# A change to a kernel

A Trainium2 kernel in Tile. Each change is traced through the code before it is run; then its result is given, and at the end why.

## The inputs

From the reference program:

~~~python
kernel_name = 'mk_cond_resid_d2_seqx_r8_4ef627'
~~~

The reference program's inputs, by name, type and shape:

~~~text
x: float32 [64, 32, 512]
itok_B_0_15: int32 [64]
itok_Bx16_0_63: int32 [64, 16]
itok_B_207_1644: int32 [64]
L0_cond_weights: float32 [16, 32, 32]
L1_cond_Wq: float32 [4096, 512]
L1_cond_Wk: float32 [1024, 512]
L1_cond_Wv: float32 [1024, 512]
L1_cond_Wo: float32 [512, 4096]
L1_cond_q_norm_w: float32 [128]
L1_cond_k_norm_w: float32 [128]
L1_cond_k_cache: float32 [64, 32, 8, 128]
L1_cond_v_cache: float32 [64, 32, 8, 128]
~~~

## The kernel

This version passes the check below. Parts that the changes do not touch are left out, as marked.

~~~python
import math
from collections import defaultdict
from contextlib import ExitStack
import numpy as np
import concourse.bass as bass
import concourse.tile as tile
from concourse import mybir
from concourse.masks import make_identity
from concourse._compat import with_exitstack
F32 = mybir.dt.float32
I32 = mybir.dt.int32
AF = mybir.ActivationFunctionType
ALU = mybir.AluOpType
AX = mybir.AxisListType
PSUM = bass.MemoryType.PSUM
DRAM = bass.MemoryType.DRAM
P = 128
B, S, HID = 64, 32, 512
D, HQ, HK = 128, 32, 8
# ... lines 20 to 22 left out
LK = L + S
NCOND = 16
BT = P // S
NT = B // BT
NHH = 2
GH = HK // NHH
QH = GH * REP
KC = HID // P
# ... lines 31 to 43 left out
SLABS = 1
# ... lines 45 to 48 left out
TRIG = 2
DEN_LOW, DEN_HIGH = 1e-15, 1e15
@with_exitstack
def cond_resid_paged_attention_kernel(
    ctx: ExitStack,
    tc: tile.TileContext,
    x: bass.AP,
    cond: bass.AP,
    lens: bass.AP,
    lens_row: bass.AP,
    pages: bass.AP,
    pages_v: bass.AP,
    w_cond: bass.AP,
    wq: bass.AP,
    wk: bass.AP,
    wv: bass.AP,
    wo: bass.AP,
    qn_w: bass.AP,
    kn_w: bass.AP,
    kt: bass.AP,
    vc: bass.AP,
    inv_freq: bass.AP,
    out: bass.AP,
):
    nc = tc.nc
    HD = D // 2
    const = ctx.enter_context(tc.tile_pool(name="const", bufs=1))
    dram = ctx.enter_context(tc.tile_pool(name="dram", bufs=1, space=DRAM))
    whole = ExitStack()
    whole.enter_context(tc.manual_schedule(engines={mybir.EngineType.SP, mybir.EngineType.PE}))
# ... lines 79 to 82 left out
    freq = const.tile([P, HD], F32, tag="freq", name="freq")
# ... lines 84 to 89 left out
    ident = const.tile([P, P], F32, tag="ident", name="ident")
    make_identity(nc, ident)
    row_i = const.tile([P, 1], I32, tag="row_i", name="row_i")
    nc.vector.tensor_scalar(row_i, part_i, S - 1, None, ALU.bitwise_and)
    row = const.tile([P, 1], F32, tag="row", name="row")
    nc.vector.tensor_copy(row, row_i)
    bds = [const.tile([P, P], F32, tag=f"bd{i}", name=f"bd{i}") for i in range(2)]
    for bd in bds:
# ... lines 98 to 104 left out
    half_pi = const.tile([P, 1], F32, tag="half_pi", name="half_pi")
# ... lines 106 to 108 left out
    def positions():
        nc.vector.memset(half_pi, math.pi / 2)
# ... lines 111 to 113 left out
    def reduced(t0, tmp):
        t1 = t0 + TRIG
        n = TRIG * HD
        ang, turns, red = (tmp[:, i, :] for i in range(3))
        nc.vector.tensor_tensor(
            ang.rearrange("p (t f) -> p t f", f=HD),
            freq.unsqueeze(1).to_broadcast([P, TRIG, HD]),
            pos[:, t0:t1].unsqueeze(2).to_broadcast([P, TRIG, HD]),
            ALU.mult,
        )
        nc.vector.tensor_scalar(turns, ang, 1.0 / TWO_PI, ROUND, ALU.mult, ALU.add)
        nc.vector.tensor_scalar(turns, turns, ROUND, None, ALU.subtract)
        nc.vector.scalar_tensor_tensor(red, turns, -C1, ang, ALU.mult, ALU.add)
        nc.vector.scalar_tensor_tensor(red, turns, -C2, red, ALU.mult, ALU.add)
        nc.vector.scalar_tensor_tensor(red, turns, -C3, red, ALU.mult, ALU.add)
        nc.vector.tensor_scalar(red, red, PI_IN, -PI_IN, ALU.min, ALU.max)
    def sines(trig, tmp):
        _, turns, red = (tmp[:, i, :] for i in range(3))
        nc.scalar.activation(trig[:, 1, :, :].rearrange("p t f -> p (t f)"), red, AF.Sin)
        nc.scalar.activation(turns, red, AF.Abs)
        nc.scalar.activation(
            trig[:, 0, :, :].rearrange("p t f -> p (t f)"),
            turns,
            AF.Sin,
            bias=half_pi,
            scale=-1.0,
        )
# ... lines 141 to 153 left out
    x1t_d = [
        dram.tile([P, KC * P], F32, tag=f"x1t_d{t}", name=f"x1t_d{t}") for t in range(NT)
    ]
    x1_d = [
        dram.tile([S, KC, BT, P], F32, tag=f"x1_d{t}", name=f"x1_d{t}") for t in range(NT)
# ... lines 159 to 169 left out
    def run(exact):
        with ExitStack() as pools:
            steps_of(exact, pools)
    def steps_of(exact, pools):
        def pool(name, bufs, **kw):
            return pools.enter_context(
                tc.tile_pool(name=f"{name}_{int(exact)}", bufs=bufs, **kw)
            )
        wpool = pool("weights", 1)
        kv = pool("kv", 1 if exact else 2)
        act = pool("act", 2)
        work = pool("work", 2)
        small = pool("small", 4)
        if exact:
# ... lines 184 to 191 left out
        uid = f"x{int(exact)}"
# ... lines 193 to 199 left out
        if exact:
# ... lines 201 to 203 left out
        wt = {}
        def load_w(kind, hh, g=0, part=slice(0, 4), eng=nc.sync):
            if kind == "q":
                src = wq[:, (hh * QH + g * REP) * D : (hh * QH + (g + 1) * REP) * D]
            elif kind == "o":
# ... lines 209 to 211 left out
            if part.start == 0:
                wt[kind, hh, g] = wpool.tile(
                    [P, 4, 512], F32, tag=f"w{kind}{g}", name=f"w{kind}{g}_{hh}_{uid}"
                )
            t = wt[kind, hh, g]
            if kind == "o" and not exact:
                src = src.rearrange("(h j p) e -> h p j e", h=REP, p=S)
                for h in range(part.start, part.stop):
                    nc.sync.dma_start(t[h * S : (h + 1) * S, :, :], src[h])
                return
            eng.dma_start(t[:, part, :], src.rearrange("(c p) e -> p c e", p=P)[:, part, :])
        def load_parts(which, hh, at):
            if 0 <= at < 2 * len(which):
                kind, g = which[at // 2]
                load_w(kind, hh, g, slice(at % 2 * 2, at % 2 * 2 + 2))
        outputs = [("o", g) for g in range(GH)]
        def conditions(t, kind):
            _, number = nc.values_load_multi_w_load_instructions(
                cond_row[:, t, :],
                engines=[kind],
                min_val=0,
                max_val=NCOND - 1,
                skip_runtime_bounds_check_because="a batch's condition is one of those there are",
            )
            return number
        def load_cond_weights(t, eng=nc.sync, kind=mybir.EngineType.SP):
            number = conditions(t, kind)
            for i in range(BT):
                blk = slice(i * S, (i + 1) * S)
                eng.dma_start(
                    bds[t % 2][blk, blk],
                    w_cond.rearrange("(n s) e -> n s e", s=S)[bass.ds(number[i], 1)].rearrange(
                        "o s e -> (o s) e"
                    ),
                )
        last_k = []
        def page_numbers(b):
            with ExitStack() as order:
                if exact and last_k:
                    order.enter_context(tc.issue_after(last_k[0]))
                _, page = nc.values_load_multi_w_load_instructions(
                    pages_sb[b : b + 1, :],
                    engines=[mybir.EngineType.SP],
                    min_val=0,
                    max_val=PAGES - 1,
                    skip_runtime_bounds_check_because="a block table names pages of the cache",
# ... lines 258 to 260 left out
        def load_k(hh, b, half):
# ... lines 262 to 264 left out
            k_raw = kv.tile(
                [P, HP, GH, PSIZE], F32, tag="k_t", name=f"k_t_{hh}_{b}_{half}_{uid}", bufs=3
            )
            for j in range(HP):
                nc.sync.dma_start(
                    k_raw[:, j, :, :].rearrange("p g r -> p (g r)"),
                    kt[hh, bass.ds(page[half * HP + j], 1)].rearrange("o d e -> (o d) e"),
                )
            return k_raw
        def load_all(hh, b):
            k_raw = kv.tile([P, NPP, GH, PSIZE], F32, tag="k_all", name=f"k_t_{hh}_{b}_{uid}")
            page = page_numbers(b)
            for j in range(NPP):
                nc.sync.dma_start(
                    k_raw[:, j, :, :].rearrange("p g r -> p (g r)"),
                    kt[hh, bass.ds(page[j], 1)].rearrange("o d e -> (o d) e"),
                )
                r, c = j % BT * PSIZE, j // BT
                ins = nc.sync.dma_start(
                    v_ring[r : r + PSIZE, c, :, 0:D],
                    vc.rearrange("(p r h) (g d) -> p h r g d", r=PSIZE, h=NHH, g=GH)[
                        bass.ds(page[j], 1), hh
# ... lines 287 to 291 left out
        def fetch(n, c, **place):
            place = place or {"tag": "raw", "bufs": RAW}
# ... lines 294 to 296 left out
            raw = work.tile([P, GH, D], F32, name=f"raw_{b}_{c}_{uid}", **place)
            nc.gpsimd.indirect_dma_start(
# ... lines 299 to 301 left out
                in_offset=bass.IndirectOffsetOnAxis(
# ... lines 303 to 306 left out
        def fill_v(b, c, raw):
# ... lines 308 to 310 left out
            if c % 2 == 0:
                both = slice(c, c + 2)
# ... lines 313 to 321 left out
        def x1_a(st):
            if st.pair is None:
                tag = "sums" if st.n and not exact else "acc"
                st.acc = work.tile([P, HID], F32, tag=tag, name=f"acc_{st.name}", bufs=2)
            else:
                i = st.n % 2
                if i == 0:
                    st.pair.read = work.tile(
                        [P, 2, HID], F32, tag="os", name=f"read_{st.name}", bufs=1
                    )
                st.acc = st.pair.read[:, i]
            src = acc_d[st.t] if st.hh else x[st.t * P : (st.t + 1) * P, :]
            nc.sync.dma_start(st.acc, src)
        def x1_t(st):
            if st.hh:
                st.x1t = work.tile([P, KC, P], F32, tag="x1t", name=f"x1t_{st.name}", bufs=1)
                nc.sync.dma_start(st.x1t.rearrange("p c q -> p (c q)"), x1t_d[st.t])
        def x1_c(st):
            if st.hh:
                return
            pm = ps_p.tile([P, KC, P], F32, tag="pp", name=f"pmix_{st.name}")
            bd = bds[st.t % 2]
            if exact:
                flat = pm.rearrange("p c q -> p (c q)")
                nc.tensor.matmul(flat, bd, st.acc, start=True, stop=True)
                nc.vector.tensor_tensor(st.acc, flat, st.acc, ALU.add)
                return
            for c in range(KC):
                nc.tensor.matmul(
                    pm[:, c, :],
                    st.acc[:, c * P : (c + 1) * P],
                    bd,
                    start=c == 0,
                    stop=c == KC - 1,
                    skip_group_check=True,
                )
            x1_copy(st, pm)
        def x1_copy(st, pm):
            if st.pair is None:
                st.x1t = work.tile(
# ... lines 362 to 368 stand in the diff
                return
            if exact:
                pm = ps_p.tile([P, KC, P], F32, tag="pp", name=f"px1t_{st.name}")
                for c in range(KC):
                    nc.tensor.transpose(pm[:, c, :], st.acc[:, c * P : (c + 1) * P], ident)
                x1_copy(st, pm)
                return
            nc.vector.transpose(
                st.acc.rearrange("p (j d) -> p j d", d=S),
                st.x1t.rearrange("p c (b s) -> p (c b) s", s=S),
            )
        def with_own(t):
            bd = bds[t % 2]
# ... lines 382 to 388 stand in the diff
                    st.acc[k * S : (k + 1) * S].rearrange("s (j d) -> s j d", d=S),
                )
        trigs = {}
        def new_trig(t0):
            trig = spare.get(("trig", t0))
            if trig is None:
                trig = work.tile(
                    [P, 2, TRIG, HD], F32, tag="trig", name=f"trig{t0}_{uid}", bufs=1
                )
            trigs[t0 // TRIG] = trig
            return trigs[t0 // TRIG]
        def rot_tile(st, kind):
            table = work.tile([P, 2, 2, HD], F32, tag="rot", name=f"rot_{kind}_{st.name}", bufs=4)
            st.rot[kind] = table
            return table
        def rot_tables(st, kinds=("q", "k")):
            trig = trigs[st.t // TRIG]
            c, s = trig[:, 0, st.t % TRIG, :], trig[:, 1, st.t % TRIG, :]
            for kind in kinds:
                w, table = norm_w[kind], rot_tile(st, kind)
                w1, w2 = w[:, 0:HD], w[:, HD:D]
                nc.gpsimd.tensor_tensor(table[:, 0, 0, :], w1, c, ALU.mult)
                nc.gpsimd.tensor_tensor(table[:, 0, 1, :], w2, c, ALU.mult)
                nc.vector.scalar_tensor_tensor(
                    table[:, 1, 0, :], w2, -1.0, s, ALU.mult, ALU.mult
                )
                nc.gpsimd.tensor_tensor(table[:, 1, 1, :], w1, s, ALU.mult)
        def keep_rot(st, kind, eng=nc.sync):
            eng.dma_start(rot_d[st.t, kind], st.rot[kind].rearrange("p a e f -> p (a e f)"))
        def load_rot(st, kind):
            nc.sync.dma_start(rot_tile(st, kind).rearrange("p a e f -> p (a e f)"), rot_d[st.t, kind])
        def project(st, w, name):
            pp = ps_p.tile([P, 512], F32, tag="pp", name=name)
            for c in range(KC):
                nc.tensor.matmul(
                    pp, st.x1t[:, c, :], w[:, c, :], start=(c == 0), stop=(c == KC - 1)
                )
            return pp
        def squares(pp, name):
            sq = work.tile([P, 4, D], F32, tag="w2", name=f"sq_{name}", bufs=1)
            ms = small.tile([P, 4], F32, tag="ms", name=f"ms_{name}")
            for h in range(4):
                nc.scalar.activation(
                    sq[:, h, :],
                    pp[:, h * D : (h + 1) * D],
# ... lines 434 to 437 left out
            rs = small.tile([P, 4], F32, tag="rs", name=f"rs_{name}")
            nc.gpsimd.tensor_scalar(ms, ms, EPS, None, ALU.add)
            nc.gpsimd.tensor_tensor(rs, ms, minus_half, ALU.pow)
            return rs
        def norm_rope(st, pp, name, kind, rs, to=None):
            cw, sw = st.rot[kind][:, 0], st.rot[kind][:, 1]
            p4 = pp.rearrange("p (h e f) -> p h e f", h=4, e=2)
            r = work.tile([P, 4, 2, HD], F32, tag="w1", name=f"rope_{name}", bufs=1)
            nc.vector.tensor_tensor(
                r.rearrange("p h e f -> p h (e f)"),
                pp.rearrange("p (h d) -> p h d", h=4),
# ... lines 449 to 451 left out
            u = work.tile([P, 4, 2, HD], F32, tag="w2", name=f"ropeu_{name}", bufs=1)
            for e in range(2):
                nc.vector.tensor_tensor(
                    u[:, :, e, :],
                    p4[:, :, 1 - e, :],
                    sw[:, e, :].unsqueeze(1).to_broadcast([P, 4, HD]),
# ... lines 458 to 461 left out
            def scaled():
                nc.vector.tensor_tensor(
                    rd if to is None else to,
                    rd,
                    rs.unsqueeze(2).to_broadcast([P, 4, D]),
# ... lines 467 to 470 left out
        def transposed(rd, name):
            pt = ps_p.tile([P, 4, P], F32, tag="pp", name=f"pt_{name}")
            for h in range(4):
                nc.tensor.transpose(pt[:, h, :], rd[:, h, :], ident)
            return pt
        def columns(st, bt):
            return q_ring[:, bt if exact else (st.n * BT + bt) % (BT + 1)]
        kept, in_slots = [], []
        def turn_rows(st, i, rd):
            tag = "pn" if norm_at[0] else "slab"
            part = work.tile([P, 4, P], F32, tag=tag, name=f"rows{i}_{st.name}", bufs=1)
# ... lines 482 to 486 left out
        def spread(st, bt):
            src = heads_d[st.n].rearrange("k (b d) i c -> b k d (i c)", b=BT)[bt]
            to = columns(st, bt).rearrange("p i c -> p (i c)")
            for k in range(4):
                eng = nc.gpsimd if st is steps[-1] else nc.sync
                eng.dma_start(to[k * S : (k + 1) * S], src[k])
        def by_tensor(st):
            return st.n < 2 or exact
        EARLY = {0: "z", 1: "u2", 2: "sums", 3: "os"}
        outputs_due, squared = [], []
        def finish(st, i, pp, name, kind):
            outputs_due.append((st, i, pp, name, kind))
            while outputs_due and (st.pair is None or not in_slots):
                square_next()
                norm_next()
                norm_end()
        def square_next():
            if outputs_due and not squared:
                _, _, pp, name, _ = outputs_due[0]
                squared.append(squares(pp, name))
        begun, norm_at = [], [None]
        def norm_next():
            if squared:
                st, i, pp, name, kind = outputs_due.pop(0)
                begun.append(normed(st, i, pp, name, kind, squared.pop()))
# ... lines 512 to 514 left out
        def normed(st, i, pp, name, kind, rs):
            if not by_tensor(st):
                scaled = norm_rope(st, pp, name, kind, rs)
                return lambda: turn_rows(st, i, scaled())
            if exact:
                to = rows[:, :, i, :]
            else:
                tag = EARLY.get(i, "slab")
                to = work.tile(
# ... lines 524 to 527 left out
                    bufs={"slab": SLABS, "sums": 2}.get(tag, 1),
                )
            st.rows[i] = to
            return norm_rope(st, pp, name, kind, rs, to)
        def to_columns(st, i, copy=nc.scalar.copy):
            pt = transposed(st.rows[i], f"{i}_{st.name}")
            p4 = pt.rearrange("p h (b s) -> p b h s", b=BT)
            first = 0 if exact else st.n * BT % (BT + 1)
            n = min(BT, BT + 1 - first)
            to = q_ring[:, :, i, :].rearrange("p b (h s) -> p b h s", h=4)
            copy(to[:, first : first + n], p4[:, 0:n])
            if n < BT:
                copy(to[:, 0 : BT - n], p4[:, n:BT])
        def k_a(st):
            name = f"k_{st.name}"
            finish(st, GH, project(st, wt["k", st.hh, 0], f"pp_{name}"), name, "k")
# ... lines 544 to 547 left out
        def v_product(st):
            return project(st, wt["v", st.hh, 0], f"pp_v_{st.name}")
# ... lines 550 to 552 left out
        def v_copy(st, pp):
            nc.scalar.copy(new_v(st), pp.rearrange("p (g d) -> p g d", g=GH))
        def q_a(st, g):
            name = f"q_{st.name}_{g}"
            finish(st, g, project(st, wt["q", st.hh, g], f"pp_{name}"), name, "q")
        def q_b(st, g):
            to_columns(st, g)
        SETS = [(("q", 0), ("q", 1)), (("q", 2), ("q", 3)), (("k", 0), ("v", 0))]
# ... lines 561 to 568 left out
        def pair_x(pair):
            pair.x = early.rearrange("p (i c q) -> p i c q", i=7, c=2)
            for i, st in enumerate(pair.both):
                st.x1t = pair.x[:, 2 * i : 2 * i + 2].rearrange("p a c q -> p (a c) q")
        def load_x(st):
            nc.sync.dma_start(st.x1t.rearrange("p c q -> p (c q)"), x1t_d[st.t])
        def sums_x(pair, which=(0, 1)):
# ... lines 576 to 582 left out
        def halves(hh, k):
            w0, w1 = (wt[kind, hh, g] for kind, g in SETS[k])
            flat = lambda w, i: w[:, 2 * i : 2 * i + 2, :].rearrange("p c e -> p (c e)")
            return flat(w0, 0), flat(w0, 1), flat(w1, 0), flat(w1, 1)
        def sums_tile(name):
            return work.tile([P, 2 * 512], F32, tag="sums", name=name, bufs=2)
# ... lines 589 to 591 left out
        def products(pair, k):
# ... lines 593 to 607 left out
            def bank(what):
                return ps_p.tile([P, 512], F32, tag="pp", name=f"{what}_{name}")
            def temp(what):
                return work.tile([P, 512], F32, tag=what, name=f"{what}_{name}", bufs=1)
            def add(to, a, b):
                nc.vector.tensor_tensor(to, a, b, ALU.add)
            def done(st, e, src):
                kind, g = e
                finish(st, g if kind == "q" else GH, src, f"{kind}{g}_{st.name}", kind)
# ... lines 617 to 640 left out
            def p5():
                t["c"] = bank("pc")
                product(t["c"], S1, w(T1), True)
                if values_too:
                    add(new_v(s1), p4(t["u3"]), p4(t["c"]))
                else:
                    t["u3"] = temp("u3")
                    add(t["u3"], t["c"], t["z"])
# ... lines 649 to 655 left out
            def p7():
                product(t["b"], S3, t[3])
                if values_too:
                    t["u3"] = temp("u3")
                    add(t["u3"], t["b"], t["z"])
                else:
                    add(t["u3"], t["b"], t["u3"])
                    done(s1, e1, t["u3"])
# ... lines 664 to 671 left out
        def out_proj(st, part, halfway=None):
            if part.start == 0:
                st.po = ps_p.tile([P, HID], F32, tag="pp", name=f"pout_{st.name}")
            for i in range(part.start, part.stop):
                if halfway and i == 3 * QH // 4:
                    halfway()
                nc.tensor.matmul(
                    st.po,
                    st.ot[:, i, :],
                    wt["o", st.hh, i // 4][:, i % 4, :],
# ... lines 682 to 684 left out
            if part.stop == QH:
                nc.vector.tensor_tensor(st.acc, st.po, st.acc, ALU.add)
                if exact or st is steps[-1]:
                    store(st)
        def w_out(hh, what, i, n):
            lo, hi = slice(0, HID // 2), slice(HID // 2, HID)
# ... lines 691 to 694 left out
            return wt["o", hh, i // REP][:, i % REP : i % REP + n, cols]
        def shift_o(hh, g, op=ALU.subtract):
            t = wt["o", hh, g]
            lo, hi = t[:, :, 0 : HID // 2], t[:, :, HID // 2 : HID]
            nc.vector.tensor_tensor(hi, hi, lo, op)
        class Both:
# ... lines 701 to 703 left out
            def bank(self, what):
                return ps_p.tile([P, 2, HID // 2], F32, tag="pp", name=f"{what}_{self.name}")
# ... lines 706 to 720 left out
            def add(self, st, k, a):
                to = st.acc[:, k * (HID // 2) : (k + 1) * (HID // 2)]
                nc.vector.tensor_tensor(to, a, to, ALU.add)
            def first(self, e):
# ... lines 725 to 741 left out
            def sums(self, k):
# ... lines 743 to 745 left out
                if k == 0:
                    self.x1 = work.tile(
                        [P, QH // 2, P], F32, tag="os", name=f"os_{self.name}", bufs=1
                    )
                    nc.vector.tensor_tensor(self.x1, a21, a22, ALU.add)
                elif k == 1:
# ... lines 752 to 769 left out
            def t23(self, j):
                t = work.tile([P, 2, 2, HID // 2], F32, tag="sums", name=f"ts{j}_{self.name}", bufs=2)
# ... lines 772 to 807 left out
            def plan(self, n):
                for slot, e in zip(range(3, 11), range(8)):
                    later_of(n, slot, lambda e=e: self.first(e))
                n += 1
                self.t = {}
                for k in range(3):
                    at(n, 1 + k, lambda k=k: self.sums(k))
                for slot, e in zip((3, 4, 6, 7), range(4)):
                    later_of(n, slot, lambda e=e: self.p53(e))
                at(n, 8, lambda: self.t23(0))
                for j in range(4):
                    if j:
                        later_of(n, 9 + j, lambda j=j: self.p4_of(j - 1))
                    later_of(n, 9 + j, lambda j=j: self.p67(j))
                    later_of(n, 9 + j, lambda j=j: self.t4(j))
                    if j < 3:
                        later_of(n, 9 + j, lambda j=j: self.t23(j + 1))
                later_of(n, 13, lambda: self.p4_of(3), self.last)
        def store(st):
            nc.sync.dma_start(
                out[st.t * P : (st.t + 1) * P, :] if st.hh else acc_d[st.t], st.acc
            )
        def reload(st):
            st.acc = work.tile([P, HID], F32, tag="acc", name=f"res_{st.name}", bufs=2)
            if st.hh:
# ... lines 833 to 839 stand in the diff
        def new_ot(st):
            st.ot = act.tile([P, QH, P], F32, tag="ot", name=f"ot_{st.name}", bufs=2)
        class Batch:
            def __init__(self, st, bt):
                self.st, self.bt = st, bt
                self.n = st.n * BT + bt
                self.name = f"{st.name}_{bt}"
                self.b = st.t * BT + bt
                self.k_raw, self.k, self.pr, self.po = [], {}, {}, {}
                if exact:
                    self.k_raw = load_all(st.hh, self.b)
                self.v_t = v_ring
            def load_half(self):
                self.k_raw.append(load_k(self.st.hh, self.b, len(self.k_raw)))
            def fill(self, c):
                fill_v(self.b, c, raws.pop((self.n, c)))
        def part_of(ba, j):
            if ba.n == NHH * NT * BT - 1:
                return j // 2 * 2, j % 2
            return j % 2 * 2, j // 2
        def queries(ba, g):
            return columns(ba.st, ba.bt)[:, g, :]
        def head_keys(ba, j, eng=None):
            k = spare.get(("kh", ba.n, j))
            if k is None:
                k = work.tile([P, L], F32, tag="kh", name=f"kh_{ba.name}_{j}", bufs=KH)
            g, half = part_of(ba, j)
            to = k.rearrange("p (i j r) -> p i j r", i=2, r=PSIZE)
            src = ba.k_raw[half][:, :, g : g + 2, :].rearrange("p j i r -> p i j r")
            if eng is nc.scalar:
                nc.scalar.copy(to, src)
            else:
                nc.vector.tensor_copy(to, src)
            ba.k[j] = k.rearrange("p (i c k) -> p i c k", i=2, k=P)
        def scores(ba, j):
# ... lines 875 to 886 left out
            if pr is None:
                pr = work.tile([P, VC * P], F32, tag="pr", name=f"pr_{ba.name}_{j}", bufs=2)
            pr = pr.rearrange("p (c i q) -> p c i q", c=2, i=2)
            nc.scalar.activation(pr, ps, AF.Exp, scale=SCALE)
            ba.pr[j] = pr
        def new_scores(st):
            ps = ps_p.tile([P, GH, P], F32, tag="pp", name=f"psn_{st.name}")
            for g in range(GH):
                for bt in range(BT):
                    own = slice(bt * S, (bt + 1) * S)
                    nc.tensor.matmul(
                        ps[own, g, :],
                        columns(st, bt)[:, GH, g * S : (g + 1) * S],
# ... lines 900 to 903 left out
            st.pn = work.tile([P, GH, P], F32, tag="pn", name=f"pn_{st.name}", bufs=1)
            nc.scalar.activation(st.pn, ps, AF.Exp, scale=SCALE)
        def new_values(st, g0):
            if g0 == 0:
                st.nv = work.tile(
                    [P, BT, GH, D + 1], F32, tag="nv", name=f"nv_{st.name}", bufs=1
                )
            pv = [
                ps_p.tile([P, 2, D + 1], F32, tag="pp", name=f"pnv_{st.name}_{g0}_{bt}")
                for bt in range(BT)
            ]
            for i in range(2):
                for bt in range(BT):
                    own = slice(bt * S, (bt + 1) * S)
# ... lines 918 to 924 left out
            for bt in range(BT):
                last["act"] = nc.scalar.copy(st.nv[:, bt, g0 : g0 + 2, :], pv[bt]).ins
        def values(ba, j):
            g, half = part_of(ba, j)
            if half == 0:
                ba.po[g] = ps_o.tile([P, 2, D + 1], F32, tag="po", name=f"po_{ba.name}_{j}")
            for c in range(2):
                for i in range(2):
                    nc.tensor.matmul(
                        ba.po[g][:, i, :],
                        ba.pr[j][:, c, i, :],
                        ba.v_t[:, 2 * half + c, g + i, :],
                        start=(half == 0 and c == 0 and i == 0),
                        stop=(half == 1 and c == 1),
                        skip_group_check=True,
                    )
            if half:
                both = slice(g, g + 2)
                t = ba.st.nv[:, ba.bt, both, :]
                nc.vector.tensor_tensor(t, ba.po[g], t, ALU.add)
                rd = rden[:, ba.b, both]
                nc.vector.reciprocal(rd, t[:, :, D])
                nc.vector.tensor_tensor(
                    t[:, :, 0:D],
                    t[:, :, 0:D],
                    rd.unsqueeze(2).to_broadcast([P, 2, D]),
                    ALU.mult,
                )
        def turn(ba, heads=slice(0, GH)):
            nc.vector.transpose(
                ba.st.ot[
                    :, heads.start * REP : heads.stop * REP, ba.bt * S : (ba.bt + 1) * S
                ].rearrange("p (g j) s -> p g j s", j=REP),
                ba.st.nv[:, ba.bt, heads, 0:D].rearrange("p g (j d) -> p g j d", d=S),
            )
        def exact_batch(ba, key_no):
            st, bt = ba.st, ba.bt
            vn_b = kv.tile([S, GH, D + 1], F32, tag="vn_b", name=f"vn_b_{ba.name}")
            nc.scalar.dma_start(vn_b, st.vn[bt * S : (bt + 1) * S, :, :])
# ... lines 964 to 967 left out
            for g in range(GH):
# ... lines 969 to 974 left out
                nc.tensor.matmul(
                    ps[:, L:LK],
                    q,
                    columns(st, bt)[:, GH, g * S : (g + 1) * S],
# ... lines 979 to 981 left out
                p = work.tile([P, LK], F32, tag="sm", name=f"sm_{name}")
                nm = small.tile([P, 1], F32, tag="nm", name=f"nm_{name}")
# ... lines 984 to 986 left out
                den = small.tile([P, 1], F32, tag="den", name=f"den_{name}")
                nc.scalar.activation(p, p, AF.Exp, bias=nm, scale=-1.0, accum_out=den)
                rd = small.tile([P, 1], F32, tag="rd", name=f"rd_{name}")
# ... lines 990 to 992 left out
                for c in range(VC):
                    nc.tensor.transpose(pt[:, c, :], p[:, c * P : (c + 1) * P], ident)
                po = ps_o.tile([P, 2, P], F32, tag="po", name=f"po_{name}")
                nc.tensor.transpose(po[0:S, 1, :], p[:, L:LK], ident)
                pts = work.tile([P, VC + 1, P], F32, tag="pts", name=f"pts_{name}")
                nc.scalar.copy(pts[:, 0:VC, :], pt)
                nc.scalar.copy(pts[0:S, VC, :], po[0:S, 1, :])
# ... lines 1000 to 1004 left out
                nc.tensor.matmul(
                    o, vn_b[:, g, 0:D], pts[0:S, VC, :], start=False, stop=True
                )
                nc.vector.tensor_copy(
                    st.ot[:, g * REP : (g + 1) * REP, bt * S : (bt + 1) * S],
# ... lines 1010 to 1013 left out
        if not exact:
            nc.scalar.dma_start(freq, inv_freq.partition_broadcast(P))
            nc.scalar.dma_start(cond_row, cond.rearrange("(i s) t -> s t i", s=S)[0:1])
# ... lines 1017 to 1019 left out
        if exact:
# ... lines 1021 to 1023 left out
            key_no_i = work.tile([P, LK], I32, tag="sm", name="key_no_i")
# ... lines 1025 to 1027 left out
            for st in steps:
# ... lines 1029 to 1033 left out
                        load_w("o", st.hh, g)
                if not st.hh:
                    load_cond_weights(st.t)
                x1_a(st)
                x1_t(st)
                x1_c(st)
                x1_b(st)
                if st.t % TRIG == 0:
                    tmp = work.tile([P, 3, TRIG * HD], F32, tag="w1", name=f"ang_{st.name}", bufs=1)
                    reduced(st.t, tmp)
                    sines(new_trig(st.t), tmp)
                rot_tables(st)
                k_a(st)
                k_b(st)
                v_a(st)
                for g in range(GH):
                    q_a(st, g)
                    q_b(st, g)
                new_ot(st)
                for bt in range(BT):
                    exact_batch(Batch(st, bt), key_no)
                out_proj(st, slice(0, QH))
            return
        first, second = steps[0:2]
        x1_a(first)
# ... lines 1059 to 1064 stand in the diff
        early = work.tile([P, 7 * 2 * P], F32, tag="x", name="early", bufs=1)
        spare["kh", 0, GH - 1], spare["pr", 0, 1] = early[:, 0:512], early[:, 512:1024]
        spare["trig", TRIG] = early[:, 1024:1280].rearrange("p (a t f) -> p a t f", a=2, t=TRIG)
        pages_at = early[:, 1280 : 1280 + B * VC].bitcast(I32)
        nc.scalar.dma_start(pages_at, pages_v)
        lens_at = early[:, 1280 + B * VC : 1280 + B * VC + B].bitcast(I32)
        nc.scalar.dma_start(lens_at, lens_row.partition_broadcast(P))
        load_w("q", 0, 2, eng=nc.gpsimd)
        batch = Batch(first, 0)
# ... lines 1074 to 1100 stand in the diff
        sines(new_trig(0), trig)
        rot_tables(first)
# ... lines 1103 to 1114 stand in the diff
        fetch(0, 2)
# ... lines 1116 to 1160 stand in the diff
        new_scores(first)
        scores(later, 0)
        new_values(first, 0)
        values(batch, 2)
        values(batch, 1)
        new_values(first, 2)
        for c in (0, 1):
            later.fill(c)
            fetch(1 + (c + RAW) // VC, (c + RAW) % VC)
        head_keys(later, 2)
        head_keys(later, 3)
        in_slots.append(True)
        pairs = [Pair(m) for m in range(2, NHH * NT // 2)]
        for pair in pairs:
            pair_x(pair)
        plan, ahead, after_plan = (defaultdict(list) for _ in range(3))
        def at(n, slot, *work_of):
            plan[n, slot].extend(work_of)
        def later_of(n, slot, *work_of):
            after_plan[n, slot].extend(work_of)
        def classic(st, n, v_at):
            at(n, 2, lambda: rot_tables(st))
            at(n, 3, lambda: k_a(st))
            for kind in "qk":
                at(n, 3, lambda kind=kind: keep_rot(st, kind, nc.gpsimd))
            for g in range(GH):
                at(n, 4 + g, lambda g=g: q_a(st, g))
            at(n, v_at, lambda: v_a(st))
        def input_of(st, n, load, weights, mix, turned_at):
            at(weights[0], weights[1], lambda: load_cond_weights(st.t))
            if load:
                at(load[0], load[1], lambda: x1_a(st))
            at(n, mix - 1, lambda: with_own(st.t))
            at(n, mix, lambda: x1_c(st))
            at(n, turned_at, lambda: x1_b(st), lambda: kept.append(lambda: keep_x1(st)))
        def set_of(pair, k, n, slots):
            pieces = products(pair, k)
            for slot, names in slots.items():
                for name in names.split():
                    at(n, slot, pieces[name])
        def spread_of(st, n, slots):
            for bt, slot in enumerate(slots):
                at(n, slot, lambda bt=bt: spread(st, bt))
        def angles_of(m, n, slot, until):
            tmp = []
            def angles():
                tmp.append(work.tile([P, 3, TRIG * HD], F32, tag="w1", name=f"ang{m}", bufs=1))
                reduced(m * TRIG, tmp[0])
            at(n, slot, angles)
            at(n, until, lambda: sines(new_trig(m * TRIG), tmp[0]))
        def tables_of(pair, kind, n, slot):
            for i, st in enumerate(pair.both):
                if st.hh:
                    at(n, slot, lambda st=st: load_rot(st, kind))
                else:
                    at(n, slot + i, lambda st=st: rot_tables(st, kind))
                    at(n, slot + i, lambda st=st: keep_rot(st, kind, nc.gpsimd))
# ... lines 1218 to 1225 stand in the diff
            0,
            14,
            lambda: to_columns(second, 2, by_vector),
            lambda: to_columns(second, 3, by_vector),
        )
        input_of(steps[2], 0, (-1, 0), (-1, 0), 14, 15)
        classic(steps[2], 1, 13)
        input_of(steps[3], 1, (1, 11), (1, 6), 14, 15)
        classic(steps[3], 2, 8)
        for st in steps[2:4]:
            spread_of(st, st.n - 1, (9, 10, 11))
            ahead[st.n - 1, BT - 1].append(lambda st=st: spread(st, BT - 1))
        for pair in pairs:
            s0, s1 = pair.both
            n = s0.n - 2
            if n == 2:
                input_of(s0, 2, (1, 15), (1, 15), 4, 5)
                input_of(s1, 2, None, (2, 2), 6, 7)
                ahead[2, 1].append(lambda st=s1: x1_a(st))
                at(2, 8, lambda: shift_w(0, 0))
                at(2, 9, lambda pair=pair: sums_x(pair))
                angles_of(2, 1, 9, 9)
                tables_of(pair, "q", 2, 8)
                tables_of(pair, "k", 3, 2)
                set_of(pair, 0, 2, {9: "t2", 10: "1", 11: "6 2 t3", 12: "5 t4", 13: "3 7", 14: "4"})
# ... lines 1251 to 1304 left out
        def count(hh):
            rd = rden.rearrange("p n g -> p (n g)")
            good = work.tile([P, NT * BT * GH], F32, tag="w1", name=f"good{hh}", bufs=1)
# ... lines 1308 to 1311 left out
        valued, turned = (batch, GH - 1), [batch]
        new_ot(first)
        batches = {0: batch, 1: later, 2: after}
# ... lines 1315 to 1325 left out
        x1_a(steps[2])
        load_cond_weights(2)
# ... lines 1328 to 1346 left out
        def out_parts(n, slot):
            if n - 1 not in alone:
                where = ()
            elif n in classic_parts:
# ... lines 1351 to 1363 left out
        for st in steps:
            for bt in range(0 if st.n else 1, BT):
# ... lines 1366 to 1368 left out
                for g in range(GH):
# ... lines 1370 to 1375 left out
                    while copied <= min(this.n * GH + g + KH, NHH * NT * BT * GH - 1):
                        head_keys(batches[copied // GH], copied % GH)
# ... lines 1378 to 1385 left out
                    own = slot - (st is steps[-1])
                    if own == 0:
                        new_scores(st)
                    if slot < GH and valued is not None:
                        values(*valued)
# ... lines 1391 to 1406 left out
                    for part in out_parts(st.n, slot):
                        out_proj(steps[st.n - 1], slice(2 * part, 2 * part + 2))
# ... lines 1409 to 1425 left out
                    if slot == 15 and st is steps[-1]:
                        reload(st)
                    if slot >= GH and valued is not None:
                        values(*valued)
# ... lines 1430 to 1439 left out
        turn(turned[0], slice(0, 2))
        values(*valued)
        turn(turned[0], slice(2, GH))
        def in_range():
            count(NHH - 1)
            ones = small.tile([P, 1], F32, tag="rs", name="ones")
            nc.vector.memset(ones, 1.0)
            total = small.tile([P, 1], F32, tag="ms", name="total")
            nc.vector.tensor_reduce(total, counts, AX.X, ALU.add)
            pc = ps_p.tile([1, 1], F32, tag="pp", name="pcount")
# ... lines 1450 to 1453 left out
        def last_output(st):
            po = ps_p.tile([P, HID], F32, tag="pp", name=f"pout_{st.name}")
            for k in range(2):
                cols = slice(k * (HID // 2), (k + 1) * (HID // 2))
                for i in range(QH):
                    if k == 0 and i == 3 * QH // 4:
                        in_range()
                    nc.tensor.matmul(
                        po[:, cols],
                        st.ot[:, i, :],
                        wt["o", st.hh, i // REP][:, i % REP, cols],
# ... lines 1465 to 1468 left out
                nc.vector.tensor_tensor(st.acc[:, cols], po[:, cols], st.acc[:, cols], ALU.add)
                nc.sync.dma_start(out[st.t * P : (st.t + 1) * P, cols], st.acc[:, cols])
# ... lines 1471 to 1478 left out
def _laid_out(i):
    c = np.ascontiguousarray
    by_token = lambda a: c(np.repeat(a, S).reshape(NT, P).T)
    bt = i["itok_Bx16_0_63"]
    return {
        "x": c(i["x"]).reshape(B * S, HID),
# ... lines 1485 to 1489 left out
        "w_cond": c(i["L0_cond_weights"]).reshape(NCOND * S, S),
# ... lines 1491 to 1504 left out
def kernel(**inputs):
# ... lines 1506 to 1516 left out
    args.append(nc.dram_tensor("out_0_dram", (B * S, HID), F32, kind="ExternalOutput").ap())
# ... lines 1518 to 1520 left out
    return r.results[0]["out_0_dram"].reshape(B, S, HID)
~~~

## The check

Each version is built for the chip and then run in the instruction-level simulator with its race detector on. The run must end, and the outputs must be finite and agree with the reference within bounds. A version can fail by a data race, a semaphore race, a deadlock, NaN or inf, wrong values, a read of memory that it has not written, or a refusal by the build. The simulator fills memory that was never written with NaN and refuses most reads of bytes that still belong to an earlier tile. Tile gives a tile its slot at its first write; tiles of one tag take their slots in the order in which the code first writes them, while other ready work may be reordered; a deadlock over slots is found when the kernel is built.

## Change 1, to the kernel above

~~~diff
--- before.py
+++ after.py
@@ -362,7 +362,9 @@
                     [P, KC, P], F32, tag="x1t" if exact else "u3", name=f"x1t_{st.name}", bufs=1
                 )
             nc.scalar.copy(st.x1t, pm)
-            if st.n or exact:
+            if st.pair is not None:
+                keep_x1t(st, nc.gpsimd)
+            elif st.n or exact:
                 kept.append(lambda: keep_x1t(st, nc.sync))
         def x1_b(st):
             if st.hh:
@@ -382,7 +384,7 @@
             nc.vector.tensor_tensor(bd, bd, ident, ALU.add)
         def keep_x1t(st, eng):
             eng.dma_start(x1t_d[st.t], st.x1t.rearrange("p c q -> p (c q)"))
-        def keep_x1(st, eng=nc.sync):
+        def keep_x1(st, eng=nc.gpsimd):
             for k in range(4):
                 eng.dma_start(
                     x1_d[st.t][:, :, :, k * S : (k + 1) * S].rearrange("s c b d -> s (c b) d"),
@@ -833,7 +835,7 @@
                 nc.sync.dma_start(st.acc, acc_d[st.t])
                 return
             for b in range(BT):
-                nc.sync.dma_start(
+                nc.gpsimd.dma_start(
                     st.acc[b * S : (b + 1) * S].rearrange("s (c d) -> s c d", c=KC),
                     x1_d[st.t][:, :, b, :],
                 )
@@ -1059,6 +1061,7 @@
         w_all = work.tile([S, NCOND, S], F32, tag="pr", name="w_all", bufs=2)
         nc.sync.dma_start(w_all, w_cond.rearrange("(n s) e -> s n e", s=S))
         load_w("q", 0, 0)
+        x1_a(second)
         load_w("q", 0, 1)
         nc.scalar.dma_start(lens_sb, lens)
         load_w("k", 0, eng=nc.gpsimd)
@@ -1074,27 +1077,28 @@
         batch.load_half()
         batch.load_half()
         load_w("v", 0)
-        x1_a(second)
         def keep_warm(n):
             warm = ps_p.tile([P, P], F32, tag="pp", name="warm")
             for _ in range(n):
                 nc.tensor.matmul(warm, ident, ident, start=True, stop=True)
         keep_warm(WARM)
-        number = conditions(0, mybir.EngineType.DVE)
-        for i in range(BT):
-            blk = slice(i * S, (i + 1) * S)
-            nc.vector.tensor_tensor(
-                bds[0][blk, blk],
-                w_all[:, bass.ds(number[i], 1), :].rearrange("p o e -> p (o e)"),
-                ident[0:S, 0:S],
-                ALU.add,
-            )
+        def pick_weights(t):
+            number = conditions(t, mybir.EngineType.DVE)
+            for i in range(BT):
+                blk = slice(i * S, (i + 1) * S)
+                nc.vector.tensor_tensor(
+                    bds[t][blk, blk],
+                    w_all[:, bass.ds(number[i], 1), :].rearrange("p o e -> p (o e)"),
+                    ident[0:S, 0:S],
+                    ALU.add,
+                )
+        pick_weights(0)
         x1_c(first)
         keep_warm(6)
-        load_cond_weights(1)
         load_w("q", 0, 3)
         later = Batch(first, 1)
         later.load_half()
+        pick_weights(1)
         positions()
         trig = work.tile([P, 3, TRIG * HD], F32, tag="w1", name="trig0", bufs=1)
         reduced(0, trig)
@@ -1103,12 +1107,9 @@
         nc.vector.memset(vn_bufs[0][:, :, D : D + 1], 1.0)
         nc.vector.memset(vn_bufs[1][:, :, D : D + 1], 1.0)
         cached_rows(pages_at, lens_at)
-        trig = work.tile([P, 3, TRIG * HD], F32, tag="w1", name="trig1", bufs=1)
-        reduced(TRIG, trig)
-        q_a(first, 0)
-        sines(new_trig(TRIG), trig)
-        table = small.tile([P, 1], F32, tag="rs", name="table")
-        nc.scalar.activation(table, half_pi, AF.Exp)
+        pp = project(first, wt["q", 0, 0], "pp_q_first")
+        x1_c(second)
+        finish(first, 0, pp, f"q_{first.name}_0", "q")
         fetch(0, 0)
         fetch(0, 1)
         k_a(first)
@@ -1116,45 +1117,50 @@
         keep_x1t(first, nc.gpsimd)
         for kind in "qk":
             keep_rot(first, kind, nc.gpsimd)
-        q_a(first, 1)
+        pp = project(first, wt["q", 0, 1], "pp_q_first_1")
+        finish(first, 1, pp, f"q_{first.name}_1", "q")
+        trig = work.tile([P, 3, TRIG * HD], F32, tag="nv", name="trig1", bufs=1)
         q_a(first, 2)
         fetch(0, RAW, tag="pn", bufs=1)
+        rot_tables(second)
         q_b(first, 0)
-        head_keys(batch, 0, nc.scalar)
-        head_keys(batch, 2, nc.scalar)
         k_b(first)
-        head_keys(batch, 1, nc.scalar)
+        k_a(second)
+        for j in (0, 1):
+            head_keys(batch, j, nc.scalar)
+        reduced(TRIG, trig)
+        q_b(first, 1)
+        q_a(second, 0)
+        for j in (2, 3):
+            head_keys(batch, j, nc.scalar)
+        sines(new_trig(TRIG), trig)
+        table = small.tile([P, 1], F32, tag="rs", name="table")
+        nc.scalar.activation(table, half_pi, AF.Exp)
         later.load_half()
-        head_keys(batch, 3, nc.scalar)
         for part in (0, 1, 2):
             load_parts(outputs, 0, part)
         after = Batch(first, 2)
         after.load_half()
         new = v_product(first)
-        q_b(first, 1)
         scores(batch, 0)
         for c in (0, 1):
             batch.fill(c)
             fetch(1, c)
         v_copy(first, new)
-        x1_b(first)
-        keep_x1(first, nc.gpsimd)
-        with_own(1)
-        x1_c(second)
+        for st in (first, second):
+            x1_b(st)
+            keep_x1(st, nc.gpsimd)
         batch.fill(2)
         fetch(1, 2)
         batch.fill(3)
         scores(batch, 2)
-        values(batch, 0)
         q_a(first, 3)
         q_b(first, 2)
+        q_a(second, 1)
         head_keys(later, 0, nc.scalar)
         head_keys(later, 1, nc.scalar)
         after.load_half()
-        rot_tables(second)
-        k_a(second)
-        x1_b(second)
-        keep_x1(second, nc.gpsimd)
+        values(batch, 0)
         q_b(first, 3)
         scores(batch, 1)
         scores(batch, 3)
@@ -1218,8 +1224,8 @@
         by_vector = nc.vector.tensor_copy
         for kind in "qk":
             at(0, 5, lambda kind=kind: keep_rot(second, kind))
-        for g in range(GH):
-            at(0, 4 + g, lambda g=g: q_a(second, g))
+        for g in (2, 3):
+            at(0, 3 * g - 1, lambda g=g: q_a(second, g))
         at(0, 12, lambda: to_columns(second, GH), lambda: to_columns(second, 0, by_vector))
         at(0, 13, lambda: v_a(second), lambda: to_columns(second, 1, by_vector))
         at(
~~~

### Trace

1. Hunks in the diff's order.
- 362: `x1_copy` sends x1t to DRAM at once on gpsimd for paired steps. Otherwise `elif st.n or exact` appends to `kept`.
- 382 and 833: `keep_x1` and the loads in `reload` move from the sync queue to gpsimd (buffers `x1_d`, `st.acc`).
- 1059 and 1074: `x1_a(second)` moves up, ahead of `load_w("q", 0, 1)`. `pick_weights(t)` replaces the inline block, and `pick_weights(1)` replaces `load_cond_weights(1)` plus `with_own(1)`. It touches `w_all` (tag "pr") and `bds[1]`.
- 1103: `trig1` leaves this place, and `x1_c(second)` moves up to just after `project(first, wt["q", 0, 0], ...)`. It touches a "pp" bank and the x1t tile of `second`.
- 1116: `trig1` takes tag "nv". `rot_tables(second)`, `k_a(second)`, `q_a(second, 0)` and `q_a(second, 1)` come earlier, among the products of `first`. `x1_b(first)` and `x1_b(second)` share a loop. `values(batch, 0)` moves down.
- 1218: the plan keeps only `q_a(second, 2)` and `q_a(second, 3)`, at slots 5 and 8.

2. Hunk 362. The steps in `pairs` start at m = 2, so `first`, `second` and steps 2 and 3 take the `st.pair is None` path. For n = 0 no append happens, as before; for n = 1 the append happens, as before. For paired steps the DMA reads `st.x1t` after the ACT copy that wrote it, and Tile tracks that tile, so the read waits for it. The new queue is gpsimd, which may issue an ordinary DMA between SBUF and DRAM. Nothing wrong here.

3. Hunks 382 and 833. The write of `x1_d[t]` and the load in `reload` both go through Tile's dependency tracking of a DRAM tile. The Trainium skill (DMA: Bandwidth & Descriptors) says that one queue alone does not order a DMA that reads after one that writes, so the order must come from a semaphore, and Tile emits all of those. Source and destination are both float32, so no cast arises either. Closed by `x1_d` being a `dram.tile`.

4. `x1_a(second)` earlier. It takes tag "sums" (`tag = "sums" if st.n and not exact else "acc"`, bufs 2). The other early "sums" tile is row i = 2 of `first` through `EARLY`. Order of first writes: `second.acc`, then rows[2] of `first`, so both slots are taken, in the same order as before. The third, rows[2] of `second`, comes from the plan at slot 5. By then x1_b and keep_x1 of `second` have run, so `second.acc` has had its last accesses among the printed lines. No blockage.

5. `pick_weights(1)`. Does `bds[1]` get what `load_cond_weights(1)` plus `with_own(1)` gave? Each 32×32 block becomes `w_all[:, number[i], :] + ident[0:S, 0:S]`, for i = 0..3 at partitions 0, 32, 64 and 96. `with_own` added `ident` to the whole matrix, so the diagonal blocks agree, and `ident` is zero outside them. The off-diagonal blocks come from the setup loop `for bd in bds:`, whose body is left out but runs over both. Both SBUF inputs start at partition 0, so the two-quadrant hazard does not apply. `w_all` is live through these reads. Its "pr" slot is next wanted by a later `scores`, and its last reader, the DVE add, waits on nothing from there. Sound.

6. `x1_c(second)` early: which slot does its x1t take? The allocation is `work.tile([P, KC, P], F32, tag="x1t" if exact else "u3", ..., bufs=1)`. With `exact` false, both `first.x1t` and `second.x1t` have tag "u3" and there is one slot. `first` wrote it in `x1_c(first)`. The first write of `second.x1t` is `nc.scalar.copy(st.x1t, pm)`, which therefore needs the release of `first.x1t`. The release depends on every accessor of that tile.

7. The accessors of `first.x1t`, in code order after `x1_c(second)`:
- `k_a(first)` and `keep_x1t(first, nc.gpsimd)`
- `project(first, wt["q", 0, 1], ...)`
- `q_a(first, 2)`
- `new = v_product(first)`
- `x1_b(first)`, which reads `st.x1t` in `nc.vector.transpose`
- `q_a(first, 3)`

The readers of `second.x1t` are `k_a(second)`, `q_a(second, 0)`, its `x1_b`, `q_a(second, 1)`, and so on. Interleaved on PE: q1(first), q2(first), k(second), q0(second), v(first), q3(first), q1(second).

Is there an escape by reordering? `whole.enter_context(tc.manual_schedule(engines={SP, PE}))` names PE as manually scheduled, so PE is taken to keep the written order. Under that, `k_a(second)` stands ahead of `v_product(first)` and `q_a(first, 3)`.

8. Follow the waits.
- The matmul of `k_a(second)` reads `st.x1t[:, c, :]`, so it waits for the ACT copy.
- The ACT copy waits for slot "u3".
- Slot "u3" waits for the matmuls of `v_product(first)` and `q_a(first, 3)`.
- Those stand behind the matmul of `k_a(second)` on PE.

That is a cycle, with no bank or timing choice in it.

Does it survive if PE were free to reorder? `project` allocates `ps_p.tile([P, 512], F32, tag="pp", ...)` every time, and tiles of one tag are first written in code order. The "pp" tile of `k_a(second)` comes before that of `v_product(first)`, so the latter's first matmul cannot pass it. The cycle stands on this second ground too.

9. Why did the old order not close it? There, `x1_c(second)` came after `v_product(first)` and `x1_b(first)`, and `q_a(first, 3)` came before `k_a(second)`. The copy only had to wait for `q_a(first, 3)`, which did not depend on `second.x1t`. So one slot sufficed before, and the moved calls are what break it.

Could `second` hold another buffer? `x1_copy` rebinds `st.x1t` from `work.tile` whenever `st.pair is None`. The only other assignments printed are `x1_t` (only when `st.hh`) and `pair_x` (only for pairs). The `spare` dictionary is not consulted here.

10. The remaining places, briefly.
- `trig1` in tag "nv": 3·128 floats fit a slot sized for 4·4·129. The next "nv" tile is written in `new_values(first, 0)`, after `sines(new_trig(TRIG), trig)`. Closed.
- "slab" for the k rows: `k_b(first)` reads it before `k_a(second)` writes it.
- "z" for row 0: `q_b(first, 0)` precedes `q_a(second, 0)`. "u2" likewise: `q_b(first, 1)` precedes `q_a(second, 1)`.
- `rot_tables(second)` reads `trigs[0]`, built by `sines(new_trig(0), trig)`. Tag "rot" has four buffers, for two steps of two kinds.
- The plan: `3 * g - 1` gives slots 5 and 8 for g = 2, 3, ahead of `to_columns(second, 2, by_vector)` at slot 14.

11. Weighing. The "u3" cycle is certain on every schedule that keeps written tag order, and it lies in the startup code. No race or wrong value was found that could come first. A deadlock over slots is found while the kernel is built, before any simulated number exists. The forecast is a deadlock over the single "u3" slot, between the copy into `second.x1t` and the later reads of `first.x1t`.

Verdict before the run: it deadlocks (chance of passing: 4 in 100).

### Result

The version deadlocked.

~~~text
DeadlockException: Deadlock detected!
Tile x1t_1_x0_461 (needed by I-462, InstTensorCopy from kernel.py::364) is waiting for a slot of tag 'u3' of pool 'work_0' (bufs=1); all of that tag's slots are held by x1t_0_x0_341.
Tile pp_q_0_x0_2_540 (needed by I-541, InstMatmult from kernel.py::425) is waiting for a slot of tag 'pp' of pool 'ps_p_0' (bufs=4); all of that tag's slots are held by pmix_1_x0_456, pp_k_0_x0_488, pp_q_first_1_517, pp_q_first_451.
Tile k_t_0_1_1_x0_657 (needed by I-658, InstDMACopy from kernel.py::269) is waiting for a slot of tag 'k_t' of pool 'kv_0' (bufs=3); all of that tag's slots are held by k_t_0_0_0_x0_292, k_t_0_0_1_x0_301, k_t_0_1_0_x0_385.
If the tiles on a line above must be live at the same time, raise bufs= for their tag or give some of them another tag.
  line 1524, in kernel: with tile.TileContext(nc) as tc:
~~~

## Trying a fix

Steps 6 to 8 found it: x1t_1 (I-462, `nc.scalar.copy(st.x1t, pm)`) wants the one "u3" slot that x1t_0 holds. The stalled "pp" and "k_t" tiles are likely consequences. A second 512-float slot is needed during startup; "acc" already has one.

~~~diff
--- before.py
+++ after.py
@@ -360,5 +360,9 @@
             if st.pair is None:
                 st.x1t = work.tile(
-                    [P, KC, P], F32, tag="x1t" if exact else "u3", name=f"x1t_{st.name}", bufs=1
+                    [P, KC, P],
+                    F32,
+                    tag="x1t" if exact else "u3" if st.n else "acc",
+                    name=f"x1t_{st.name}",
+                    bufs=1 if exact or st.n else 2,
                 )
             nc.scalar.copy(st.x1t, pm)
~~~

`first.x1t` takes the second "acc" slot, and `second.x1t` has "u3" to itself until `v_a(second)` at slot 13, before step 2 mixes at 14. KC * P equals HID, so no space is added. `second.acc` uses "sums", and the printed next "acc" tiles come from `reload`. The risks are an early `reload` in left-out lines, a left-out late reader, or a hidden "pp" or "kh" cycle in the new order; none shows in the printed calls. Chance of passing: 82 in 100.

The patched version passed the check.

The run confirms that the build ends and the check passes once x1t of `first` lies in the second "acc" slot; the patched version was not run on a chip. The patch cures the fault, keeps every hunk and adds no slot. It gives up the free "acc" slot while x1t of `first` lives. The forecast left open an early `reload` or late reader in left-out lines; the pass found no fault there.

## Why change 1 failed

The rule comes from the check's text: a tile gets its slot at its first write, and the build stops when slots wait in a ring. Before the change, the call order protected the single "u3" slot: `x1_c(second)` came after `v_product(first)` and `x1_b(first)`, and `q_a(first, 3)` came before `k_a(second)`, so no reader of x1t of `first` stood behind a reader of x1t of `second`. After the change `v_product(first)` and `q_a(first, 3)` stand behind `k_a(second)`, which waits for the copy that needs the slot they must free. With x1t of `first` in "acc", the copy into x1t of `second` no longer needs its release.

On a chip. The build stops while the instructions are being ordered, so no program exists and nothing reaches a chip.

The trace in hindsight. Steps 6 to 8 decided it: one "u3" slot, a copy that needs it, and readers of the first tile written later. The ring of step 8, through `k_a(second)` and `v_product(first)`, is sound in the code. The build stuck earlier as well, at `q_a(first, 2)`, through the four "pp" buffers, which step 8 did not count. One holder, `pmix_1`, is read by the blocked copy itself. The other three likely waited for work written after that copy; the message does not say so.

Step 4 is false where it says "The third, rows[2] of `second`". `x1_a(steps[2])` is printed ahead of the main loop and takes tag "sums", so it is third and rows[2] of `second` comes later.

Step 5 rested on the left-out body of `for bd in bds:` and step 7 on how `manual_schedule` orders PE. The patched version keeps the moves of steps 3, 5 and 10 and passed, so the doubt of step 5 is settled, in the simulator only. That of step 7 stays open, but the second ground of step 8 does not need it.

To carry over. When a call that first writes a tile is moved earlier and its tag has no free buffer there, list every later access of the tile holding the slot. Check that none of them waits for the blocked write, whether behind a reader of the new tile in a queue or for a slot of any tag, PSUM buffers included.
